# A change to a kernel

A Trainium2 kernel in raw Bass. Each change is traced through the code before it is run; then its result is given, and at the end why.

## The inputs

The reference program's inputs, by name, type and shape:

~~~text
L0_attn_x: float32 [4, 1024, 128]
L0_attn_wq: float32 [1024, 128]
L0_attn_wk: float32 [1024, 128]
L0_attn_wv: float32 [1024, 128]
L0_attn_wo: float32 [128, 1024]
L0_attn_q_norm_w: float32 [1024]
L0_attn_k_norm_w: float32 [1024]
L0_ffn_gamma: float32 [128]
L0_ffn_beta: float32 [128]
L0_ffn_Wg: float32 [8, 128]
L0_ffn_bg: float32 [8]
L0_ffn_W1: float32 [8, 512, 128]
L0_ffn_b1: float32 [8, 512]
L0_ffn_W2: float32 [8, 128, 512]
L0_ffn_b2: float32 [8, 128]
L0_c: float32 [4, 128]
L0_wmod: float32 [128, 768]
L1_attn_Wq: float32 [128, 128]
L1_attn_bq: float32 [128]
L1_attn_Wk: float32 [128, 128]
L1_attn_bk: float32 [128]
L1_attn_Wv: float32 [128, 128]
L1_attn_bv: float32 [128]
L1_attn_Wo: float32 [128, 128]
L1_attn_bo: float32 [128]
L1_ffn_ln1_weight: float32 [128]
L1_ffn_ln1_bias: float32 [128]
L1_ffn_ln2_weight: float32 [128]
L1_ffn_ln2_bias: float32 [128]
L1_ffn_qkv_weight: float32 [192, 128]
L1_ffn_proj_weight: float32 [128, 128]
L1_ffn_router_weight: float32 [8, 128]
L1_ffn_moe_w1: float32 [8, 128, 256]
L1_ffn_moe_w2: float32 [8, 256, 128]
L1_c: float32 [4, 128]
L1_wmod: float32 [128, 768]
~~~

## The kernel

This version passes the check below. Parts that the changes do not touch are left out, as marked.

~~~python
from contextlib import ExitStack
import numpy as np
import concourse.bass as bass
from concourse import mybir
F32 = mybir.dt.float32
BF16 = mybir.dt.bfloat16
F32R = mybir.dt.float32r
ALU = mybir.AluOpType
ACT = mybir.ActivationFunctionType
AX = mybir.AxisListType
P = 128
B, T, D = 4, 1024, 128
TPB = T // P
NT = B * TPB
CH = 512
NCH = B * T // CH
CPT = CH // P
# ... lines 18 to 24 left out
E = 8
# ... lines 26 to 28 left out
HB = B // 2
# ... lines 30 to 33 left out
ROWS = 2 * PROWS
ZR = 4
# ... lines 36 to 40 left out
QKV2 = H1 * HD1 + 2 * KV2 * HD1
# ... lines 42 to 52 left out
class Core:
    def __init__(self, nc, ctx):
        self.nc, self.ctx = nc, ctx
    def sb(self, name, shape, dt=F32, ctx=None):
        return (ctx or self.ctx).enter_context(self.nc.sbuf_tensor(name, shape, dt))
    def ps(self, name, shape, ctx):
        return ctx.enter_context(self.nc.psum_tensor(name, shape, F32))
    def sems(self, ctx, prefix, *names):
        s = [self.nc.alloc_semaphore(f"{prefix}_{n}") for n in names]
        ctx.callback(self.clear, s)
        return s
# ... lines 64 to 71 left out
class Norm:
    def __init__(self, nc, K, name, src, hat, st):
        self.nc, self.K, self.src, self.hat = nc, K, src, hat
# ... lines 75 to 82 left out
    def statistics(self, dve, b):
        self.moments(dve, b)
        self.aggregate(dve, b)
# ... lines 86 to 97 left out
    def deviation(self, pool, b):
        s = slice(b * TPB, (b + 1) * TPB)
        pool.wait_ge(self.ve_done, b + 1)
        self.nc.gpsimd.tensor_tensor(self.rstd[:, s], self.ve[:, s], self.K.neghalf[:, s], ALU.pow
                                     ).then_inc(self.rs_done, 1)
    def normalised_even(self, act, b):
        act.wait_ge(self.shift_done, b + 1)
        self.even_tiles(act, b, 0)
        self.even_tiles(act, b, 1)
# ... lines 107 to 110 left out
    def normalised_odd(self, dve, b):
        s = slice(b * TPB, (b + 1) * TPB)
        dve.wait_ge(self.rs_done, b + 1)
        self.nc.vector.scalar_tensor_tensor(out=self.shift[:, s], in0=self.mv[:, s, 0], scalar=-1.0,
                                            in1=self.rstd[:, s], op0=ALU.mult, op1=ALU.mult).then_inc(self.shift_done, 1)
        for t in range(b * TPB + 1, (b + 1) * TPB, 2):
            self.nc.vector.tensor_scalar(self.hat[:, t, :], self.src[:, t, :], self.mv[:, t, 0:1],
                                         self.rstd[:, t:t + 1], ALU.subtract, ALU.mult).then_inc(self.hat_odd, 1)
# ... lines 119 to 121 left out
    def turn(self, pe, banks, b):
        for c in range(2 * b, 2 * b + 2):
            self.wait_normalised(pe, (c + 1) * CPT)
            if c >= len(banks):
                pe.wait_ge(self.turn_read, c - len(banks) + 1)
            for t in range(CPT):
                m = self.nc.tensor.transpose(banks[c % len(banks)][:, t, :], self.hat[:, c * CPT + t, :],
                                             self.K.ident[:])
            m.then_inc(self.turned, 1)
    def affine(self, act, banks, b, scale, bias):
        for c in range(2 * b, 2 * b + 2):
            act.wait_ge(self.turned, c + 1)
            self.nc.scalar.activation(self.K.hT[:, c * CH:(c + 1) * CH],
                                      banks[c % len(banks)][:].rearrange("p t d -> p (t d)"),
                                      ACT.Identity, bias=bias, scale=scale).then_inc(self.turn_read, 1)
def double_norm_stage(nc, K, A, name, layer, scale, shift, arrays, before=None):
    with ExitStack() as st:
        hat = K.sb(name + "_hat", [P, NT, D], ctx=st)
        hat2 = K.sb(name + "_hat2", [P, NT, D], ctx=st)
        aff = K.sb(name + "_affine", [P, 2], ctx=st)
# ... lines 142 to 145 left out
        banks = [K.ps(f"{name}_ps{i}", [P, CPT, P], st) for i in range(4)]
        (aff_in, scaled, shifted) = K.sems(st, name, "affine_in", "scaled", "shifted")
        with nc.Block() as block:
            @block.sync
            def _(sp):
                for i, a in enumerate(arrays):
                    sp.dma_start(aff[:, i:i + 1], A[a].rearrange("(p a) -> p a", a=1)).then_inc(aff_in, 16)
                sp.wait_ge(aff_in, 32)
            @block.vector
            def _(dve):
                def first_statistics(b):
                    if b >= B:
                        return
                    if before:
                        before.add(dve, b)
                        before.wait_added(dve, b)
                    N1.statistics(dve, b)
                def modulate(b):
# ... lines 164 to 171 left out
                    nc.vector.tensor_tensor(K.nat[:, b * TPB:(b + 1) * TPB, :], h,
                                            bc(K.mod_rows[:, layer, b, shift - GA, :], 1, TPB), ALU.add
                                            ).then_inc(shifted, 1)
                    dve.wait_ge(shifted, b + 1)
# ... lines 176 to 187 left out
            def _(pool):
                N1.deviation(pool, 0)
                N1.deviation(pool, 1)
                N2.deviation(pool, 0)
                N1.deviation(pool, 2)
                N2.deviation(pool, 1)
                N1.deviation(pool, 3)
                N2.deviation(pool, 2)
                N2.deviation(pool, 3)
            @block.tensor
            def _(pe):
                if before:
                    before.products(pe)
                for b in range(B):
                    N2.turn(pe, banks, b)
            @block.scalar
            def _(act):
                act.wait_ge(aff_in, 32)
                if before:
                    before.turned_out(act, 0, 4)
                N1.normalised_even(act, 0)
                if before:
                    before.turned_out(act, 4, NCH)
                for b in range(B):
                    N2.normalised_even(act, b)
# ... lines 213 to 277 stand in the diff
        cT = K.sb("cT", [P, 2, B], ctx=st)
        wmod = K.sb("wmod", [P, 2, 6 * D], ctx=st)
# ... lines 280 to 289 left out
        N = Norm(nc, K, "n0a", K.x, hat, st)
# ... lines 291 to 294 left out
        banks = [K.ps(f"n0a_ps{i}", [P, CPT, P], st) for i in range(4)]
        (c_in, wn_in, e_done, chain, cols_mm, cols_out, scales, const_set, rows_mm, rows_out, row_chain, rows_stored,
         rows_in, g_mm, *x_in) = K.sems(
# ... lines 298 to 300 left out
        with nc.Block() as block:
            @block.sync
            def _(sp):
# ... lines 304 to 306 left out
                for b in range(B):
                    src = A["L0_attn_x"][b].rearrange("(t p) d -> p t d", p=P)
                    sp.dma_start(K.x[:, b * TPB:(b + 1) * TPB, :], src).then_inc(x_in[b], 16)
                sp.dma_start(K.ident[:], A["identity"]).then_inc(x_in[B], 16)
# ... lines 311 to 363 left out
            def _(pool):
                nc.gpsimd.memset(K.neghalf[:], -0.5).then_inc(const_set, 1)
                pool.wait_ge(const_set, 1)
                for b in range(B):
                    N.deviation(pool, b)
# ... lines 369 to 429 left out
            def _(sp):
                load_weights(sp)
            @block.gpsimd
            def _(pool):
                fill(pool)
# ... lines 435 to 525 left out
def window_attention_stage(nc, K, A, gram, hq, hk, M, N1, N2, aff_in):
    with ExitStack() as st:
# ... lines 528 to 539 left out
        (w_in, filled, cleared) = K.sems(st, "win0", "w_in", "filled", "rows_cleared")
# ... lines 541 to 553 left out
        FILLS = ROWS // P // ZR
# ... lines 555 to 574 left out
        tp = K.ps("probsT_ps", [P, 4, P], st)
        op = K.ps("o_ps", [P, 4, BLK], st)
        wp = [K.ps(f"wo_ps{i}", [P, CPT, D], st) for i in range(2)]
# ... lines 578 to 586 left out
        PER = GRP * PAIRS
# ... lines 588 to 598 left out
        place = {unit: n for n, unit in enumerate(units)}
# ... lines 600 to 606 left out
        with nc.Block() as block:
# ... lines 608 to 805 left out
            def _(dve):
# ... lines 807 to 820 left out
                def routed(g):
                    b, at = routed_at(g)
# ... lines 823 to 861 left out
                def residual(b):
                    dve.wait_ge(wo_mm, PAIRS * (b + 1))
                    for i in range(2):
                        xs = K.x[:, b * TPB + i * CPT:b * TPB + (i + 1) * CPT, :]
                        v.tensor_tensor(xs, xs, wp[i][:], ALU.add).then_inc(x_added, 1)
# ... lines 867 to 894 left out
            def _(pool):
                M.constants(pool)
                for g in range(G):
# ... lines 898 to 910 left out
                    b, at = routed_at(g)
# ... lines 912 to 936 left out
class RouteBeside:
    B_ = B - 1
    def __init__(self, nc, K, M, N1, N2):
        self.nc, self.K, self.M, self.N1, self.N2 = nc, K, M, N1, N2
    def buffers(self, st):
        K = self.K
        self.bank = [K.ps(f"n0b_ps{i}", [P, CPT, P], st) for i in range(2)]
        (self.turned, self.turn_out, self.scaled, self.shifted) = K.sems(
            st, "n0b", "turned", "turn_out", "scaled", "shifted")
        logits, counts = (x[:].rearrange("p t d -> p (t d)") for x in self.bank)
# ... lines 947 to 950 left out
        v, K, M, N1, N2, b = self.nc.vector, self.K, self.M, self.N1, self.N2, self.B_
# ... lines 952 to 980 left out
        t_, K, M, N2, b = self.nc.tensor, self.K, self.M, self.N2, self.B_
# ... lines 982 to 999 left out
    def scalar(self, act, j):
        a, K, M, b = self.nc.scalar, self.K, self.M, self.B_
# ... lines 1002 to 1005 left out
        elif j == 6:
            for i in range(2):
                act.wait_ge(self.turned, i + 1)
                a.activation(K.hT[:, (2 * b + i) * CH:(2 * b + i + 1) * CH],
                             self.bank[i][:].rearrange("p t d -> p (t d)"), ACT.Identity,
                             bias=M.affine[:, 1:2], scale=M.affine[:, 0:1]).then_inc(self.turn_out, 1)
# ... lines 1012 to 1018 left out
        M, N1, N2, b = self.M, self.N1, self.N2, self.B_
# ... lines 1020 to 1027 left out
class ScatterBeside:
    def __init__(self, M, N):
        self.M, self.N = M, N
# ... lines 1031 to 1038 left out
    def gpsimd(self, pool, block_begun):
        for n in range(4 * TPB):
            block_begun(n + 1)
# ... lines 1042 to 1048 stand in the diff
        self.SUMS = {min(j + 1, NBK): c for c, j in enumerate(steps)}
        self.nc, self.K, self.name, self.M, self.layer, self.N, self.last = nc, K, name, M, layer, N, last
    def buffers(self, st):
        K, name = self.K, self.name
        self.yg = K.sb(name + "_yg", [P, HB * TPB, 2, D], ctx=st)
        (self.first, self.summed, self.gated, self.added, *self.got) = K.sems(
            st, name, "first", "summed", "gated", "added", *(f"gathered{c}" for c in range(2 * HB)))
    def gather(self, first, last, block_begun):
        for n in range(first, last):
            t, c = divmod(n, 2)
            if n % self.per_block == 0:
                block_begun(1 + n // self.per_block)
# ... lines 1061 to 1066 stand in the diff
            c = self.SUMS[j]
            for t in range(c * CPT, (c + 1) * CPT):
# ... lines 1069 to 1072 left out
            gate = K.mod_rows[:, self.layer, c * CPT // TPB, GB - GA, :]
# ... lines 1074 to 1076 left out
            v.tensor_tensor(K.x[:, ts, :], K.x[:, ts, :], yg[:, ts, 0, :], ALU.add).then_inc(self.added, 1)
        if self.N is not None:
            if j in (12, 20):
                b = (12, 20).index(j)
                dve.wait_ge(self.added, 2 * b + 2)
                self.N.statistics(dve, b)
            if j in (15, 22):
                self.N.normalised_odd(dve, (15, 22).index(j))
    def tensor(self, pe, j):
        pass
    def scalar(self, act, j):
# ... lines 1088 to 1091 left out
                self.nc.scalar.activation(self.yg[:, t, 0, :], self.yg[:, t, 0, :], ACT.Copy,
                                          scale=self.M.weight[:, 0, t:t + 1]).then_inc(self.first, 1)
# ... lines 1094 to 1099 stand in the diff
        self.gather(3 * TPB, 4 * TPB, block_begun)
        self.last(pool, self)
class RoutedExperts:
    def __init__(self, nc, K, A, name, F, blocks, biased, router, bias, renormalise, st):
        self.nc, self.K, self.A, self.name, self.F = nc, K, A, name, F
        self.blocks, self.biased, self.router_in, self.bias_in = blocks, biased, router, bias
        self.renormalise = renormalise
        self.affine = K.sb(name + "_affine", [P, 2], ctx=st)
        self.slot = K.sb(name + "_slot", [P, 2, NT], mybir.dt.uint32, ctx=st)
        self.weight = K.sb(name + "_weight", [P, 2, NT], ctx=st)
        self.table = K.sb(name + "_table", [P, 2, NBKP], mybir.dt.int32, ctx=st)
    def router_buffers(self, st):
        K, name = self.K, self.name
        self.wg = K.sb(name + "_wg", [P, E], ctx=st)
        self.bg = K.sb(name + "_bg", [P, E], ctx=st)
        self.low = K.sb(name + "_lower", [P, E * E], ctx=st)
        self.before = K.sb(name + "_before", [P, P], ctx=st)
        self.ones = K.sb(name + "_ones", [P, P], ctx=st)
# ... lines 1118 to 1136 left out
        self.rel = K.sb(name + "_rel", [P, HB, 2, TPB], ctx=st)
        self.base_f = K.sb(name + "_base", [P, 2, TPB], ctx=st)
        (self.router_loaded, self.ones_set, self.logit_mm, self.shifted, self.exped, self.chose, self.prefixed,
         self.counted, self.placed, self.chain, self.scattered, self.final) = K.sems(
# ... lines 1141 to 1150 stand in the diff
        self.over = K.sb(name + "_over", [P, E, STEPS_OF], ctx=st)
        self.nb = K.sb(name + "_nb", [P, 3, E], ctx=st)
        self.le = K.sb(name + "_le", [P, NBK, E], ctx=st)
        self.tf = K.sb(name + "_tf", [P, NBK], ctx=st)
    def load_router(self, sp, A):
        loads = [(self.wg[:], self.router_in), (self.low[:], A["lower"]), (self.before[:], A["before"]),
                 (self.steps[:], A["steps"].partition_broadcast(P))]
        if self.bias_in is not None:
            loads.append((self.bg[:], self.bias_in.partition_broadcast(P)))
        for dst, src in loads:
            sp.dma_start(dst, src).then_inc(self.router_loaded, 16)
        sp.wait_ge(self.router_loaded, 16 * len(loads))
    def constants(self, pool):
        g = self.nc.gpsimd
        g.memset(self.ones[:], 1.0).then_inc(self.ones_set, 1)
        g.memset(self.keep[:], 1.0).then_inc(self.ones_set, 1)
        pool.wait_ge(self.ones_set, 2)
        g.memset(self.keep[:, :, 0:1], 0.0).then_inc(self.ones_set, 1)
    def wait_router(self, eng):
        eng.wait_ge(self.router_loaded, 16 * (4 + (self.bias_in is not None)))
# ... lines 1171 to 1191 stand in the diff
        ins.then_inc(self.chain, 1)
        dve.wait_ge(self.chain, self.n)
    def shift_logits(self, dve, b, src=None):
        v = self.nc.vector
        if b == 0:
# ... lines 1197 to 1203 stand in the diff
        self.step(dve, v.tensor_reduce(self.mx[:], src, AX.X, ALU.max))
        v.tensor_tensor(self.lg[:], src, bc(self.mx[:], 2, E), ALU.subtract).then_inc(self.shifted, 1)
    def exponentials(self, act, b):
        act.wait_ge(self.shifted, b + 1)
        self.nc.scalar.activation(self.ex[:], self.lg[:], ACT.Exp).then_inc(self.exped, 1)
# ... lines 1209 to 1242 left out
    def choose(self, dve, b):
        self.probabilities(dve, b)
        self.compare(dve)
        self.order(dve)
        self.weights(dve, b)
    def place(self, dve, b, before=None):
        v, step = self.nc.vector, self.step
        dve.wait_ge(self.prefixed, b + 1)
        if b % HB:
# ... lines 1252 to 1256 left out
            dve.wait_ge(self.ones_set, 3)
        flat = "p e t -> p (e t)"
# ... lines 1259 to 1265 stand in the diff
        v.tensor_reduce(self.rel[:, b % HB], self.picked[:], AX.X, ALU.add).then_inc(self.placed, 1)
    def totals(self, act, b):
        act.wait_ge(self.prefixed, b + 1)
# ... lines 1269 to 1275 stand in the diff
        marks, number = self.steps[:, 0:STEPS_OF], self.steps[:, STEPS_OF:]
        blocks, first, upto = (self.nb[:, i, :] for i in range(3))
        passed, expert = self.le[:], self.tf[:]
        dve.wait_ge(self.placed, (part + 1) * HB)
        total = self.cum[:, (part + 1) * HB - 1, :, TPB]
# ... lines 1281 to 1294 left out
        dve.wait_ge(self.final, (part + 1) * HB)
# ... lines 1296 to 1299 left out
    def scatter(self, pool, N, b, first, last):
        pool.wait_ge(self.final, b + 1)
        N.wait_normalised(pool, (b + 1) * TPB)
        for t in range(b * TPB + first, b * TPB + last):
            for c in range(2):
                self.nc.gpsimd.indirect_dma_start(
                    self.K.moe_rows, bass.IndirectOffsetOnAxis(ap=self.slot[:, c, t:t + 1], axis=0), N.hat[:, t, :], None
                ).then_inc(self.scattered, 16)
# ... lines 1308 to 1316 left out
    def wait_scattered(self, pool, batches):
        pool.wait_ge(self.scattered, 16 * 2 * TPB * batches)
XB, WBUF, YB = 6, 6, 8
# ... lines 1320 to 1322 left out
    _, values = nc.values_load_multi_w_load_instructions(table[:, j:j + n], engines=(engine,), min_val=0, max_val=top)
    return zip(range(j, j + n), values)
def block_stage(nc, K, name, M, gelu, layer, part, beside):
    F = M.F
# ... lines 1327 to 1329 left out
    with ExitStack() as st:
# ... lines 1331 to 1338 left out
        yp = K.ps(name + "_yps", [P, CH], st)
# ... lines 1340 to 1343 left out
        x_in, w_in, stored = moved[:XB], moved[XB:XB + WBUF], moved[XB + WBUF:]
        with nc.Block() as block:
            @block.gpsimd
            def _(pool):
                beside.gpsimd(pool, lambda j: pool.wait_ge(turned, min(j, NBK)))
# ... lines 1349 to 1365 left out
            def _(pe):
                def turn(j):
                    pe.wait_ge(x_in[j % XB], 16 * (j // XB + 1))
                    if j >= 1:
                        pe.wait_ge(x_out, j)
                    for a in range(H):
                        m = nc.tensor.transpose(xp[:, a * P:(a + 1) * P], xi[:, j % XB, a, :], K.ident[:])
                    m.then_inc(turned, 1)
# ... lines 1374 to 1422 left out
            def _(dve):
# ... lines 1424 to 1440 left out
                def residual(i):
# ... lines 1442 to 1466 left out
            def _(pool):
                for t in range(NT // 2):
                    for c in range(2):
                        slot = M.slot[:, c, NT // 2 + t:NT // 2 + t + 1]
                        nc.gpsimd.indirect_dma_start(
                            yg[:, t, c, :], None, K.moe_rows, bass.IndirectOffsetOnAxis(ap=slot, axis=0)
                        ).then_inc(got[t // CPT], 16)
# ... lines 1474 to 1498 left out
            def _(sp):
                for c in range(NCH // 2, NCH):
                    sp.wait_ge(added, c - NCH // 2 + 1)
                    store_chunk(sp, K, out, c, stored)
                sp.wait_ge(stored, 16 * NCH // 2)
# ... lines 1504 to 1516 left out
def gather_qkv_stage(nc, K, A, M, N, v_nat, parts_dram, load_quad):
    with ExitStack() as st:
# ... lines 1519 to 1534 left out
        banks = [K.ps(f"n1a_ps{i}", [P, CPT, P], st) for i in range(4)]
        with nc.Block() as block:
# ... lines 1537 to 1623 left out
            def _(dve):
                v = nc.vector
                def combine(c):
# ... lines 1627 to 1637 left out
                    v.tensor_tensor(K.x[:, ts, :], K.x[:, ts, :], yg[:, own, 0, :], ALU.add).then_inc(added, 1)
# ... lines 1639 to 1652 left out
                dve.wait_ge(w_in, 16 * 6)
                v.tensor_copy(bqs[:, 1:2], bqk[:, 1:2])
                v.tensor_scalar(bqs[:, 0:1], bqk[:, 0:1], HD1 ** -0.5, None, ALU.mult).then_inc(b_s, 1)
                for b in range(B):
# ... lines 1657 to 1661 left out
                    if HB <= b + 1 < B:
                        combine(2 * b + 3)
                        dve.wait_ge(added, 2 * (b + 1 - HB) + 2)
# ... lines 1665 to 1669 left out
def full_attention_stage(nc, K, A, wo, M):
    parts = nc.dram_tensor("qk_parts_dram", [2, 3, P, B * T], BF16, kind="Internal").ap()
    mdram = nc.dram_tensor("neg_max_dram", [2, 3, 2 * TPB * P], BF16, kind="Internal").ap()
    with ExitStack() as st:
# ... lines 1674 to 1677 left out
        (ops_set,) = K.sems(st, "att1z", "operands_set")
        flat = "p a h t -> p (a h t)"
        def load(eng, sem, ring, batch, quad, halves=(0, 1)):
            for m in halves:
                row = m * HALF
                for i, (dst, order) in enumerate(((qs, Q_PART), (ks, K_PART))):
                    for slot, part in enumerate(order):
                        first = quad * 32 + m * 16
                        src = parts[i, part, first:first + 16, batch * T:(batch + 1) * T]
                        eng.dma_start(dst[row + slot * HD1:row + (slot + 1) * HD1, ring],
                                      src.rearrange("(h d) t -> d h t", d=HD1)).then_inc(sem, 16)
                eng.dma_start(qs[row + MROW:row + MROW + 3, ring], qs[row + MROW + 3:row + MROW + 6, ring]
# ... lines 1690 to 1711 stand in the diff
        pr = K.sb("probs1", [P, 2, 4, CH], ctx=st)
        osb = K.sb("o_sb", [P, 2, CH], ctx=st)
# ... lines 1714 to 1718 left out
        s1 = [K.ps(f"s1_ps{i}", [P, T], st) for i in range(2)]
        s2 = [K.ps(f"s2_ps{i}", [P, CH], st) for i in range(3)]
# ... lines 1721 to 1725 left out
        HU = UNITS // 2
        AHEAD = HU + 8
# ... lines 1728 to 1738 left out
        def max_done_at(k):
            h, last = divmod(AHEAD + 2 * k, HU)
# ... lines 1741 to 1751 left out
        place = {use: r for r, use in enumerate(uses)}
# ... lines 1753 to 1759 left out
        with nc.Block() as block:
# ... lines 1761 to 1809 left out
            def _(pe):
                def first_pass(u, c):
# ... lines 1812 to 1816 left out
                    mm = nc.tensor.matmul(s1[u % 2][:, c * CH:(c + 1) * CH],
# ... lines 1818 to 1940 left out
class GatedProjection:
    def __init__(self, nc, K, name, w_in, bias_in, st):
        self.nc, self.K, self.w_in, self.bias_in = nc, K, w_in, bias_in
        self.w = K.sb(name + "_w", [P, D], ctx=st)
        self.bias = K.sb(name + "_bias", [P, D], ctx=st)
        self.wg = K.sb(name + "_w_gated", [P, B, D], ctx=st)
        self.bg = K.sb(name + "_bias_gated", [P, B, D], ctx=st)
        (self.loaded, self.gated, self.turned, self.t_out, self.y_mm, self.added) = K.sems(
            st, name, "w_in", "gated", "turned", "turned_out", "y_mm", "added")
        self.name = name
    def buffers(self, st):
        K, name = self.K, self.name
        self.aT = K.sb(name + "_aT", [P, NCH, CH], ctx=st)
        self.tp = [K.ps(f"{name}_tps{i}", [P, CPT, P], st) for i in range(2)]
        self.yp = [K.ps(f"{name}_yps{i}", [P, CPT, D], st) for i in range(2)]
    def load(self, sp):
        sp.dma_start(self.w[:], self.w_in).then_inc(self.loaded, 16)
        sp.dma_start(self.bias[:], self.bias_in.partition_broadcast(P)).then_inc(self.loaded, 16)
    def gate(self, pool):
        g = self.nc.gpsimd
        pool.wait_ge(self.loaded, 32)
        for b in range(B):
            ga = self.K.mod_rows[:, 1, b, GA - GA, :]
            g.tensor_tensor(self.wg[:, b, :], self.w[:], ga, ALU.mult).then_inc(self.gated, 1)
# ... lines 1965 to 1968 left out
    def products(self, pe):
        pe_, K = self.nc.tensor, self.K
        for c in range(NCH + 1):
            if c < NCH:
                if c >= 2:
                    pe.wait_ge(self.t_out, c - 1)
                for t in range(CPT):
                    m = pe_.transpose(self.tp[c % 2][:, t, :], K.nat[:, c * CPT + t, :], K.ident[:])
                m.then_inc(self.turned, 1)
            if c >= 1:
                k = c - 1
                b = k * CH // T
                pe.wait_ge(self.t_out, k + 1)
                if k >= 2:
                    pe.wait_ge(self.added, k - 1)
# ... lines 1984 to 1987 left out
    def turned_out(self, act, first, last):
        for c in range(first, last):
            act.wait_ge(self.turned, c + 1)
            self.nc.scalar.copy(self.aT[:, c, :], self.tp[c % 2][:].rearrange("p t d -> p (t d)")
                                ).then_inc(self.t_out, 1)
    def add(self, dve, b):
        for c in range(2 * b, 2 * b + 2):
            dve.wait_ge(self.y_mm, c + 1)
            h = self.K.x[:, c * CPT:(c + 1) * CPT, :]
# ... lines 1997 to 2003 stand in the diff
    R = H1 // KV2
    with ExitStack() as st:
        w = K.sb("x_wT", [P, QKV2], ctx=st)
        wp = K.sb("x_projT", [P, D], ctx=st)
        q = K.sb("x_q", [P, NT, QW], ctx=st)
        k = K.sb("x_k", [P, NT, KW], ctx=st)
        vv = K.sb("x_v", [P, NT, KW], ctx=st)
        pd = K.sb("x_prod", [P, 2, TPB, QW], ctx=st)
        at = K.sb("x_attended", [P, 2, TPB, QW], ctx=st)
        aT = K.sb("x_attendedT", [P, 4, CH], ctx=st)
# ... lines 2014 to 2066 stand in the diff
                        nc.scalar.copy(vv[:, t2, :], y[:, :, QW + KW:QKV2]).then_inc(qkv_out, 1)
                def exponentials(s):
                    act.wait_ge(below_max, s + 1)
                    row = sc[:, first[s]:first[s] + s + 1, :]
                    nc.scalar.activation(row, row, ACT.Exp, scale=HD1 ** -0.5).then_inc(exped, 1)
                def turned_out(s):
                    for c in (2 * s, 2 * s + 1):
# ... lines 2074 to 2090 stand in the diff
                return bc(ap.rearrange("p t (g d) -> p (t g) d", d=HD1), 2, R)
            def tiles(s):
                return slice(s * TPB, (s + 1) * TPB)
            @block.vector
            def _(dve):
# ... lines 2096 to 2102 left out
                def scores(s):
                    dve.wait_ge(qkv_out, (s + 1) * TPB // 2)
# ... lines 2105 to 2120 left out
                def weighted(s):
# ... lines 2122 to 2131 left out
                    if s >= 2:
                        dve.wait_ge(turned, 2 * (s - 1))
# ... lines 2134 to 2142 left out
                    r.then_inc(attended, 1)
                def residual(s):
                    for c in (2 * s, 2 * s + 1):
# ... lines 2146 to 2163 stand in the diff
        K.x = K.sb("x", [P, NT, D])
        K.nat = K.sb("nat", [P, NT, D])
        K.hT = K.sb("hT", [P, B * T])
        K.mod_cols = K.sb("mod_cols", [P, 2, 6, B])
        K.mod_rows = K.sb("mod_rows", [P, 2, B, 6 - GA, D])
        K.ident = K.sb("ident", [P, P])
        K.neghalf = K.sb("neghalf", [P, NT])
        K.moe_rows = nc.dram_tensor("moe_rows", [ROWS, D], F32, kind="Internal").ap()
        with ExitStack() as st:
            M = RoutedExperts(nc, K, A, "moe0", F0, A["L0_ffn_blocks"], True, A["L0_ffn_WgT"], A["L0_ffn_bg"], True, st)
            with ExitStack() as s1:
# ... lines 2175 to 2181 left out
                M.table_buffers(s1)
                (aff_in,) = K.sems(s1, "n0bw", "affine_in")
                window_attention_stage(nc, K, A, gram, hq, hk, M, N1, N2, aff_in)
                block_stage(nc, K, "moe0b", M, ACT.Gelu, 0, 0, RouteBeside(nc, K, M, N1, N2))
# ... lines 2186 to 2198 stand in the diff
                for c in range(NCH // 2):
                    pool.wait_ge(beside.added, c + 1)
                    store_chunk(pool, K, out, c, stored)
                pool.wait_ge(stored, 16 * NCH // 2)
            block_stage(nc, K, "moe1c", M, ACT.Gelu_apprx_tanh, 1, 1, GatherBeside(nc, K, "moe1h", M, 1, 2, None, store_first))
            gather_stage(nc, K, "moe1g", M, 1, out)
def constants():
# ... lines 2206 to 2215 left out
    before = (np.arange(P)[:, None] < np.arange(P)[None, :]).astype(np.float32)
# ... lines 2217 to 2227 left out
def kernel(**inputs):
# ... lines 2229 to 2232 left out
    data = {n: _np.asarray(inputs[n]) for n in AS_IS}
    for n, of in TURNED.items():
        data[n] = _np.swapaxes(_np.asarray(inputs[of]), -1, -2)
# ... lines 2236 to 2247 left out
    arrays, A = {}, {}
    for n, a in data.items():
        a = _np.ascontiguousarray(a)
        arrays[f"in_{n}"] = a
        A[n] = nc.dram_tensor(f"in_{n}", a.shape, _mybir.dt.from_np(a.dtype), kind="ExternalInput").ap()
# ... lines 2253 to 2256 left out
~~~

## The check

Each version is built for the chip and then run in the instruction-level simulator with its race detector on. The run must end, and the outputs must be finite and agree with the reference within bounds. A version can fail by a data race, a semaphore race, a deadlock, NaN or inf, wrong values, a read of memory that it has not written, or a refusal by the build. The simulator fills memory that was never written with NaN and refuses most reads of bytes that still belong to an earlier tile.

## Change 1, to the kernel above

~~~diff
--- before.py
+++ after.py
@@ -213,65 +213,6 @@
                     if b + 1 < B:
                         N1.normalised_even(act, b + 1)
                     N2.affine(act, banks, b, aff[:, 0:1], aff[:, 1:2])
-def last_norm_stage(nc, K, A, name, arrays, M, N):
-    with ExitStack() as st:
-        aff = M.affine
-        M.router_banks(st)
-        M.table_buffers(st)
-        banks = [K.ps(f"{name}_ps{i}", [P, CPT, P], st) for i in range(4)]
-        (aff_in,) = K.sems(st, name + "w", "affine_in")
-        with nc.Block() as block:
-            @block.sync
-            def _(sp):
-                for i, a in enumerate(arrays):
-                    sp.dma_start(aff[:, i:i + 1], A[a].rearrange("(p a) -> p a", a=1)).then_inc(aff_in, 16)
-                sp.wait_ge(aff_in, 32)
-                M.load_router(sp, A)
-            @block.vector
-            def _(dve):
-                N.statistics(dve, 0)
-                N.statistics(dve, 1)
-                N.normalised_odd(dve, 0)
-                N.statistics(dve, 2)
-                N.normalised_odd(dve, 1)
-                N.statistics(dve, 3)
-                for b in range(B):
-                    M.shift_logits(dve, b)
-                    M.choose(dve, b)
-                    if b + 2 < B:
-                        N.normalised_odd(dve, b + 2)
-                    M.place(dve, b)
-                    if b % HB == HB - 1:
-                        M.tabulate(dve, b // HB)
-            @block.gpsimd
-            def _(pool):
-                M.constants(pool)
-                for b in range(B):
-                    N.deviation(pool, b)
-                for b in range(HB):
-                    M.scatter(pool, N, b, 0, TPB)
-                M.wait_scattered(pool, HB)
-            @block.tensor
-            def _(pe):
-                for b in range(B):
-                    N.turn(pe, banks, b)
-                    M.logits(pe, N, b)
-                    if b >= 1:
-                        M.prefix(pe, b - 1)
-                M.prefix(pe, B - 1)
-            @block.scalar
-            def _(act):
-                act.wait_ge(aff_in, 32)
-                N.normalised_even(act, 0)
-                N.normalised_even(act, 1)
-                N.affine(act, banks, 0, aff[:, 0:1], aff[:, 1:2])
-                for b in range(B):
-                    if b + 1 < B:
-                        N.affine(act, banks, b + 1, aff[:, 0:1], aff[:, 1:2])
-                    M.exponentials(act, b)
-                    if b + 2 < B:
-                        N.normalised_even(act, b + 2)
-                    M.totals(act, b)
 def start_stage(nc, K, A, gram):
     rows_dram = nc.dram_tensor("mod_rows_dram", [2 * B * 6 * D], F32, kind="Internal").ap()
     with ExitStack() as st:
@@ -1042,7 +983,8 @@
             self.M.scatter_one(pool, self.N, HB + n // (2 * TPB), n % (2 * TPB))
         self.M.wait_scattered(pool, B)
 class GatherBeside:
-    def __init__(self, nc, K, name, M, layer, per_block, N=None, last=None):
+    def __init__(self, nc, K, name, M, layer, per_block, N=None, last=None, between=None):
+        self.between = between
         self.per_block = per_block
         steps = [(c + 1) * 2 * CPT // per_block + 2 for c in range(2 * HB)]
         self.PRODUCTS = {min(j, NBK - 1): c for c, j in enumerate(steps)}
@@ -1061,6 +1003,8 @@
             self.nc.gpsimd.indirect_dma_start(
                 self.yg[:, t, c, :], None, self.K.moe_rows,
                 bass.IndirectOffsetOnAxis(ap=self.M.slot[:, c, t:t + 1], axis=0)).then_inc(self.got[t // CPT], 16)
+            if self.between is not None and n % 4 == 3:
+                self.between(self.pool, n // 4)
     def vector(self, dve, j):
         v, K, M, yg = self.nc.vector, self.K, self.M, self.yg
         if j in self.SUMS:
@@ -1094,6 +1038,7 @@
         if self.N is not None and j in (16, 22):
             self.N.normalised_even(act, (16, 22).index(j))
     def gpsimd(self, pool, block_begun):
+        self.pool = pool
         self.gather(0, 3 * TPB, block_begun)
         if self.N is not None:
             self.N.deviation(pool, 0)
@@ -1141,10 +1086,11 @@
             st, name + "r", "router_in", "ones_set", "logit_mm", "shifted", "exp", "chosen", "prefix_mm", "counted", "placed",
             "chain", "scattered", "final")
         self.n = 0
-    def router_banks(self, st):
+    def router_banks(self, st, n=2):
         K, name = self.K, self.name
-        self.lp = [K.ps(f"{name}_logits_ps{i}", [P, CH // E, E], st) for i in range(2)]
-        self.cp = [K.ps(f"{name}_counts_ps{i}", [P, 2, CH // 2], st) for i in range(2)]
+        self.banks_of = n
+        self.lp = [K.ps(f"{name}_logits_ps{i}", [P, CH // E, E], st) for i in range(n)]
+        self.cp = [K.ps(f"{name}_counts_ps{i}", [P, 2, CH // 2], st) for i in range(n)]
     def table_buffers(self, st):
         K, name = self.K, self.name
         self.pairs = K.sb(name + "_pairs", [P, E * E], ctx=st)
@@ -1171,21 +1117,21 @@
     def logits(self, pe, N, b):
         pe.wait_ge(N.turn_read, 2 * b + 2)
         self.wait_router(pe)
-        if b >= 2:
-            pe.wait_ge(self.shifted, b - 1)
+        if b >= self.banks_of:
+            pe.wait_ge(self.shifted, b - self.banks_of + 1)
         for t in range(TPB):
             k = b * TPB + t
-            m = self.nc.tensor.matmul(self.lp[b % 2][:, t, :], self.K.hT[:, k * P:(k + 1) * P], self.wg[:],
+            m = self.nc.tensor.matmul(self.lp[b % self.banks_of][:, t, :], self.K.hT[:, k * P:(k + 1) * P], self.wg[:],
                                       start=True, stop=True)
         m.then_inc(self.logit_mm, 1)
     def prefix(self, pe, b):
         pe.wait_ge(self.chose, b + 1)
         pe.wait_ge(self.ones_set, 1)
-        if b >= 2:
-            pe.wait_ge(self.placed, b - 1)
+        if b >= self.banks_of:
+            pe.wait_ge(self.placed, b - self.banks_of + 1)
         rhs = self.chosen[:].rearrange("p t e -> p (t e)")
-        self.nc.tensor.matmul(self.cp[b % 2][:, 0, 0:TPB * E], self.before[:], rhs, start=True, stop=True)
-        self.nc.tensor.matmul(self.cp[b % 2][:, 1, 0:TPB * E], self.ones[:], rhs, start=True, stop=True
+        self.nc.tensor.matmul(self.cp[b % self.banks_of][:, 0, 0:TPB * E], self.before[:], rhs, start=True, stop=True)
+        self.nc.tensor.matmul(self.cp[b % self.banks_of][:, 1, 0:TPB * E], self.ones[:], rhs, start=True, stop=True
                               ).then_inc(self.prefixed, 1)
     def step(self, dve, ins):
         self.n += 1
@@ -1197,7 +1143,7 @@
             self.wait_router(dve)
             self.step(dve, v.tensor_copy(self.lowb[:], self.low[:]))
         dve.wait_ge(self.logit_mm, b + 1)
-        src = self.lp[b % 2][:, 0:TPB, :] if src is None else src
+        src = self.lp[b % self.banks_of][:, 0:TPB, :] if src is None else src
         if self.bias_in is not None:
             self.step(dve, v.tensor_tensor(self.lg[:], src, bc(self.bg[:], 1, TPB), ALU.add))
             src = self.lg[:]
@@ -1259,7 +1205,7 @@
         step(dve, v.tensor_tensor_scan(self.cum[:, b].rearrange(flat), self.keep[:].rearrange(flat),
                                        self.tot[:, b % 2].rearrange(flat), 0.0, ALU.mult, ALU.add))
         if before is None:
-            before = self.cp[b % 2][:, 0, 0:TPB * E].rearrange("p (t e) -> p t e", e=E)
+            before = self.cp[b % self.banks_of][:, 0, 0:TPB * E].rearrange("p (t e) -> p t e", e=E)
         step(dve, v.tensor_tensor(self.slots[:], before, self.cum[:, b, :, 0:TPB].rearrange("p e t -> p t e"),
                                   ALU.add))
         step(dve, v.tensor_tensor(self.picked[:], bc(self.slots[:], 1, 2), self.hot[:, b % HB], ALU.mult))
@@ -1269,7 +1215,7 @@
         if b >= 2:
             act.wait_ge(self.placed, b - 1)
         self.nc.scalar.copy(self.tot[:, b % 2, :, 1:],
-                            self.cp[b % 2][:, 1, 0:TPB * E].rearrange("p (t e) -> p e t", e=E)
+                            self.cp[b % self.banks_of][:, 1, 0:TPB * E].rearrange("p (t e) -> p e t", e=E)
                             ).then_inc(self.counted, 1)
     def tabulate(self, dve, part):
         v, step = self.nc.vector, self.step
@@ -1690,22 +1636,22 @@
                               ).then_inc(sem, 16)
         LOADS = 16 * 2 * (2 * len(Q_PART) + 1)
         FILLS = 5
-        def set_up(pool, part):
+        def fill_operand(pool, k):
+            part, n = divmod(k, FILLS)
             g, ring = nc.gpsimd, slice(2 * part, 2 * part + 2)
             fills = ((qs[:, ring].rearrange(flat).bitcast(F32), 0.0),
                      (ks[32:64, ring].rearrange(flat), 1.0), (ks[96:128, ring].rearrange(flat), 1.0), (va[:, part].rearrange("p t h c -> p (t h c)"), 0.0),
                      (va[:, part, :, :, HD1:HD1 + 1].rearrange("p t h c -> p (t h) c"), 1.0))
-            for n, (dst, value) in enumerate(fills):
-                g.memset(dst, value).then_inc(ops_set, 1)
-                pool.wait_ge(ops_set, FILLS * part + n + 1)
+            g.memset(*fills[n]).then_inc(ops_set, 1)
+            pool.wait_ge(ops_set, k + 1)
         sm = dict(zip(ATT_SEMS, K.sems(st, "att1", *ATT_SEMS)))
         def clear_operands(pool, beside):
             beside.N.deviation(pool, 1)
-            set_up(pool, 0)
-            set_up(pool, 1)
+            for k in range(2 * TPB // 2, 2 * FILLS):
+                fill_operand(pool, k)
         with ExitStack() as s1:
             N = Norm(nc, K, "n1a", K.x, K.nat, s1)
-            beside = GatherBeside(nc, K, "moe0h", M, 0, 2, N, clear_operands)
+            beside = GatherBeside(nc, K, "moe0h", M, 0, 2, N, clear_operands, fill_operand)
             block_stage(nc, K, "moe0c", M, ACT.Gelu, 0, 1, beside)
             gather_qkv_stage(nc, K, A, M, N, v_nat, parts,
                              lambda sp, quad: load(sp, sm[f"loaded{quad}"], quad, 0, quad))
@@ -1997,7 +1943,7 @@
             self.nc.vector.tensor_tensor(h, h, self.yp[c % 2][:], ALU.add).then_inc(self.added, 1)
     def wait_added(self, eng, b):
         eng.wait_ge(self.added, 2 * (b + 1))
-def cross_attention_stage(nc, K, A):
+def cross_route_stage(nc, K, A, M, N):
     QW, KW = H1 * HD1, KV2 * HD1
     first = [sum(range(s + 1)) for s in range(B)]
     NP = first[-1] + B
@@ -2014,53 +1960,89 @@
         sc = K.sb("x_scores", [P, NP, TPB * H1], ctx=st)
         mx = K.sb("x_max", [P, B, TPB * H1], ctx=st)
         sm = K.sb("x_sum", [P, B, TPB * H1], ctx=st)
-        yp = [K.ps(f"x_ps{i}", [P, CH], st) for i in range(4)]
-        tp = [K.ps(f"x_tps{i}", [P, CPT, P], st) for i in range(2)]
+        M.table_buffers(st)
+        aff = M.affine
+        yp = [K.ps(f"x_ps{i}", [P, CH], st) for i in range(2)]
+        tp = K.ps("x_tps", [P, CPT, P], st)
         op = [K.ps(f"x_ops{i}", [P, CPT, D], st) for i in range(2)]
+        turn_bank = [K.ps("n1d_ps", [P, CPT, P], st)]
+        M.router_banks(st, 1)
         (w_in, wp_in, mm, qkv_out, below_max, exped, attended, turned, t_out, p_mm, added, score, chain) = K.sems(
             st, "cross", "w_in", "proj_in", "qkv_mm", "qkv_out", "below_max", "exp", "attended", "turned",
             "turned_out", "proj_mm", "added", "score", "chain")
+        (aff_in,) = K.sems(st, "n1dw", "affine_in")
         with nc.Block() as block:
             @block.sync
             def _(sp):
                 sp.dma_start(w[:], A["L1_ffn_qkvT"]).then_inc(w_in, 16)
                 sp.dma_start(wp[:], A["L1_ffn_projT"]).then_inc(wp_in, 16)
+                for i, a in enumerate(("L1_ffn_ln2_weight", "L1_ffn_ln2_bias")):
+                    sp.dma_start(aff[:, i:i + 1], A[a].rearrange("(p a) -> p a", a=1)).then_inc(aff_in, 16)
+                M.load_router(sp, A)
+                sp.wait_ge(aff_in, 32)
+            @block.gpsimd
+            def _(pool):
+                M.constants(pool)
+                N.deviation(pool, 0)
+                N.deviation(pool, 1)
+                N.deviation(pool, 2)
+                N.deviation(pool, 3)
+                for b in range(HB):
+                    M.scatter(pool, N, b, 0, TPB)
+                M.wait_scattered(pool, HB)
             @block.tensor
             def _(pe):
-                pe.wait_ge(w_in, 16)
-                for n in range(NT // 2):
-                    if n >= 4:
-                        pe.wait_ge(qkv_out, n - 3)
-                    for i in range(2):
-                        t = 2 * n + i
-                        m = nc.tensor.matmul(yp[n % 4][:, i * QKV2:(i + 1) * QKV2], K.hT[:, t * P:(t + 1) * P], w[:],
-                                             start=True, stop=True)
-                    m.then_inc(mm, 1)
-                pe.wait_ge(wp_in, 16)
-                for c in range(NCH + 1):
-                    if c < NCH:
-                        pe.wait_ge(attended, c // 2 + 1)
+                def projections(s):
+                    for n in range(s * TPB // 2, (s + 1) * TPB // 2):
+                        if n >= 2:
+                            pe.wait_ge(qkv_out, n - 1)
+                        for i in range(2):
+                            t = 2 * n + i
+                            m = nc.tensor.matmul(yp[n % 2][:, i * QKV2:(i + 1) * QKV2], K.hT[:, t * P:(t + 1) * P],
+                                                 w[:], start=True, stop=True)
+                        m.then_inc(mm, 1)
+                def output_products(s):
+                    for c in (2 * s, 2 * s + 1):
+                        pe.wait_ge(attended, s + 1)
+                        if c >= 1:
+                            pe.wait_ge(t_out, c)
+                        for t in range(CPT):
+                            m = nc.tensor.transpose(tp[:, t, :], at[:, s % 2, c % 2 * CPT + t, :], K.ident[:])
+                        m.then_inc(turned, 1)
+                        pe.wait_ge(t_out, c + 1)
                         if c >= 2:
-                            pe.wait_ge(t_out, c - 1)
+                            pe.wait_ge(added, c - 1)
                         for t in range(CPT):
-                            m = nc.tensor.transpose(tp[c % 2][:, t, :], at[:, c // 2 % 2, c % 2 * CPT + t, :],
-                                                    K.ident[:])
-                        m.then_inc(turned, 1)
-                    if c >= 1:
-                        d = c - 1
-                        pe.wait_ge(t_out, d + 1)
-                        if d >= 2:
-                            pe.wait_ge(added, d - 1)
-                        for t in range(CPT):
-                            m = nc.tensor.matmul(op[d % 2][:, t, :], aT[:, d % 4, t * P:(t + 1) * P], wp[:],
+                            m = nc.tensor.matmul(op[c % 2][:, t, :], aT[:, c % 4, t * P:(t + 1) * P], wp[:],
                                                  start=True, stop=True)
                         m.then_inc(p_mm, 1)
+                def router(s):
+                    N.turn(pe, turn_bank, s)
+                    M.logits(pe, N, s)
+                pe.wait_ge(w_in, 16)
+                projections(0)
+                projections(1)
+                projections(2)
+                pe.wait_ge(wp_in, 16)
+                output_products(0)
+                projections(3)
+                output_products(1)
+                router(0)
+                output_products(2)
+                M.prefix(pe, 0)
+                router(1)
+                output_products(3)
+                M.prefix(pe, 1)
+                router(2)
+                router(3)
+                M.prefix(pe, 2)
+                M.prefix(pe, 3)
             @block.scalar
             def _(act):
                 def projections_out(s):
                     for n in range(s * TPB // 2, (s + 1) * TPB // 2):
                         act.wait_ge(mm, n + 1)
-                        y = yp[n % 4][:, 0:2 * QKV2].rearrange("p (t c) -> p t c", t=2)
+                        y = yp[n % 2][:, 0:2 * QKV2].rearrange("p (t c) -> p t c", t=2)
                         t2 = slice(2 * n, 2 * n + 2)
                         nc.scalar.copy(q[:, t2, :], y[:, :, 0:QW])
                         nc.scalar.copy(k[:, t2, :], y[:, :, QW:QW + KW])
@@ -2074,17 +2056,39 @@
                         act.wait_ge(turned, c + 1)
                         if c >= 4:
                             act.wait_ge(p_mm, c - 3)
-                        nc.scalar.copy(aT[:, c % 4, :], tp[c % 2][:].rearrange("p t d -> p (t d)")
+                        nc.scalar.copy(aT[:, c % 4, :], tp[:].rearrange("p t d -> p (t d)")
                                        ).then_inc(t_out, 1)
+                def affine(s):
+                    N.affine(act, turn_bank, s, aff[:, 0:1], aff[:, 1:2])
+                act.wait_ge(aff_in, 32)
                 projections_out(0)
-                for s in range(B):
-                    if s + 1 < B:
-                        projections_out(s + 1)
-                    if s >= 2:
-                        turned_out(s - 2)
-                    exponentials(s)
-                turned_out(B - 2)
-                turned_out(B - 1)
+                projections_out(1)
+                exponentials(0)
+                projections_out(2)
+                exponentials(1)
+                turned_out(0)
+                projections_out(3)
+                exponentials(2)
+                turned_out(1)
+                N.normalised_even(act, 0)
+                affine(0)
+                exponentials(3)
+                M.exponentials(act, 0)
+                turned_out(2)
+                N.normalised_even(act, 1)
+                M.totals(act, 0)
+                affine(1)
+                turned_out(3)
+                N.normalised_even(act, 2)
+                M.exponentials(act, 1)
+                M.totals(act, 1)
+                affine(2)
+                N.normalised_even(act, 3)
+                M.exponentials(act, 2)
+                affine(3)
+                M.totals(act, 2)
+                M.exponentials(act, 3)
+                M.totals(act, 3)
             def grouped(ap):
                 return ap.rearrange("p t (g r d) -> p (t g) r d", r=R, d=HD1)
             def shared(ap):
@@ -2146,18 +2150,40 @@
                         dve.wait_ge(p_mm, c + 1)
                         h = K.nat[:, c * CPT:(c + 1) * CPT, :]
                         v.tensor_tensor(h, h, op[c % 2][:], ALU.add).then_inc(added, 1)
+                def finish(s):
+                    residual(s)
+                    dve.wait_ge(added, 2 * (s + 1))
+                    N.statistics(dve, s)
                 scores(0)
                 scores(1)
                 weighted(0)
                 scores(2)
+                finish(0)
                 weighted(1)
+                N.normalised_odd(dve, 0)
                 scores(3)
-                residual(0)
+                M.shift_logits(dve, 0)
+                finish(1)
                 weighted(2)
-                residual(1)
+                N.normalised_odd(dve, 1)
+                M.choose(dve, 0)
+                finish(2)
+                M.place(dve, 0)
                 weighted(3)
-                residual(2)
-                residual(3)
+                N.normalised_odd(dve, 2)
+                M.shift_logits(dve, 1)
+                M.choose(dve, 1)
+                M.place(dve, 1)
+                M.tabulate(dve, 0)
+                finish(3)
+                N.normalised_odd(dve, 3)
+                M.shift_logits(dve, 2)
+                M.choose(dve, 2)
+                M.place(dve, 2)
+                M.shift_logits(dve, 3)
+                M.choose(dve, 3)
+                M.place(dve, 3)
+                M.tabulate(dve, 1)
 def build(nc, A, out):
     with ExitStack() as ctx:
         K = Core(nc, ctx)
@@ -2186,13 +2212,12 @@
             wo = GatedProjection(nc, K, "wo1", A["L1_attn_WoT"], A["L1_attn_bo"], st)
             full_attention_stage(nc, K, A, wo, M)
             double_norm_stage(nc, K, A, "n1b", 1, CB, SB, ("L1_ffn_ln1_weight", "L1_ffn_ln1_bias"), before=wo)
-        cross_attention_stage(nc, K, A)
         with ExitStack() as st:
             M = RoutedExperts(nc, K, A, "moe1", F1, A["L1_ffn_blocks"], False, A["L1_ffn_routerT"], None, False, st)
             with ExitStack() as s1:
                 M.router_buffers(s1)
                 N = Norm(nc, K, "n1d", K.nat, K.sb("n1d_hat", [P, NT, D], ctx=s1), s1)
-                last_norm_stage(nc, K, A, "n1d", ("L1_ffn_ln2_weight", "L1_ffn_ln2_bias"), M, N)
+                cross_route_stage(nc, K, A, M, N)
                 block_stage(nc, K, "moe1b", M, ACT.Gelu_apprx_tanh, 1, 0, ScatterBeside(M, N))
             (stored,) = K.sems(st, "moe1o", "stored")
             def store_first(pool, beside):
~~~

### Trace

1. Hunks in diff order.
- `last_norm_stage` is removed, with its four `banks`, `aff_in` and block-end barrier.
- `GatherBeside.__init__` gains `between`; `gather` calls it at `n % 4 == 3`; `gpsimd` sets `self.pool`.
- `router_banks(st, n=2)` sets `banks_of`; `logits`, `prefix`, `shift_logits`, `place`, `totals` index `lp`/`cp` by it; the `shifted` wait in `logits` and the `placed` wait in `prefix` follow it.
- `set_up` becomes `fill_operand(pool, k)` on `qs`, `ks`, `va`, `ops_set`; `clear_operands` runs the remaining k.
- `cross_route_stage`: `yp` 4→2, `tp` 2→1, new `turn_bank`, `router_banks(st, 1)`, `table_buffers`, `aff_in`; new orders on all five engines.
- `build` calls it inside `s1`.

2. Fills. Gathers cover n = 0..31 (`3 * TPB` = 24, then to 32). `n % 4 == 3` gives n = 3, 7, …, 31, so k = 0..7. `range(2 * TPB // 2, 2 * FILLS)` is `range(8, 10)`. Each k = 0..9 occurs once, in order, and `pool.wait_ge(ops_set, k + 1)` matches one increment each; the total stays 10. k = 3 (zero `va`) completes before k = 4 (ones column). `self.pool` is set before the first `gather`. The `moe1h` call passes `store_first` as `last`, so `between` is None there. The count is consistent.

3. `banks_of`. Is it set for the layer-0 router? `RouteBeside` uses its own banks and `src`/`before` arguments; any layer-0 call to `router_banks`, `logits` or `totals` lies in lines left out. Where `lp` or `cp` is used, `router_banks` has run and set `banks_of`.

4. PSUM. Each tile is 512 fp32 per partition, one bank: `yp` 2, `tp` 1, `op` 2, `turn_bank` 1, `lp` 1, `cp` 1 = 8. The Trainium skill (PSUM — Partial Sum Buffer) gives 8 banks per partition, so it fits exactly. SBUF: the cross buffers now live beside `n1d_hat` (16 KiB) and the router buffers; `H1` and `NBK` are left out, so no total can be formed.

5. `yp`, `tp`, `op`. Projection n waits `qkv_out >= n - 1`, so copy-out n−2 of the same bank has ended (n = 2 waits 1, n = 15 waits 14). Transposes of chunk c wait `t_out >= c`, the copy of c−1 out of the single `tp`. The products wait `t_out >= c + 1` and `added >= c - 1`. With `len(banks)` = 1, `turn` waits `turn_read >= c` for c ≥ 1. These close.

6. `K.hT` is now both the projection input and the output of `affine(s)`. `affine(0)` writes columns 0..1023. The scalar engine has passed `act.wait_ge(mm, 16)` in `projections_out(3)` before it, so all projection reads are done. `logits` waits `turn_read >= 2b + 2`. `K.nat` statistics follow `dve.wait_ge(added, 2 * (s + 1))`, which replaces the removed stage barrier.

7. `cp` with one bank. `prefix(b)` waits `placed >= b`; `place(b-1)` read `cp[:, 0]` before its `placed` increment. `totals(b-1)` reads `cp[:, 1]` on the scalar engine; its ordering before `place` (a `counted` wait) lies in lines left out. `lp`: `logits(b)` waits `shifted >= b`, the last read of the bank.

8. Deadlock trace, early part. Vector: `scores(0..2)` need `qkv_out` 4, 8, 12, which `projections_out(0..2)` supply; `weighted(0)` follows `exponentials(0)`. `finish(0)` needs `p_mm` 2 from `output_products(0)`, which needs `attended >= 1` and `turned_out(0)`. Scalar reaches `turned_out(0)` after `exponentials(1)` (`below_max >= 2`, from `scores(1)`). `weighted(1)`, `normalised_odd(0)` (pool `deviation(0)`) proceed. `scores(3)` needs `qkv_out` 16: `projections(3)` follows `output_products(0)`, and `projections_out(3)` follows `turned_out(0)`. It proceeds.

9. `M.shift_logits(dve, 0)` waits `logit_mm >= 1`. The tensor engine needs `output_products(1)` first: `attended >= 2` holds; c = 2 waits `added >= 1`, c = 3 `added >= 2`, both from `finish(0)`; `turned_out(1)` follows `exponentials(2)` (`scores(2)` done). `router(0)` needs `normalised_even(0)` (`shift_done >= 1`, given) and `affine(0)`. All precede any blocked wait, so logits 0 arrive.

10. Middle part. Vector: `finish(1)` (`p_mm` 4 holds), `weighted(2)` (`turned >= 2`), `normalised_odd(1)`, `choose(0)` after `M.exponentials(act, 0)`, which follows `exponentials(3)` (`below_max >= 4` given). `finish(2)` needs `output_products(2)`: `attended >= 3`, `added >= 3, 4` hold; `turned_out(2)` is next on scalar. `place(0)` needs `prefix(0)` (`chose >= 1`) and possibly `totals(0)`, which follows `normalised_even(1)` (`shift_done >= 2` holds). `weighted(3)` waits `turned >= 4`, met. `normalised_odd(2)` proceeds.

11. `M.shift_logits(dve, 1)` needs `router(1)`: `affine(1)` follows `totals(0)`; `shifted >= 1` holds. Passes. `M.choose(dve, 1)` needs `M.exponentials(act, 1)`, behind `turned_out(3)` and `normalised_even(2)`. `turned_out(3)` needs `output_products(3)`: `attended >= 4` holds, `added >= 5, 6` from `finish(2)` hold, and `p_mm >= 3, 4` hold. `shift_done >= 3` holds. Then `prefix(1)` (`placed >= 1`), `totals(1)`, `place(1)`, `tabulate(0)`, `finish(3)` and `normalised_odd(3)` proceed.

12. Last part. Tensor: `router(2)`, `router(3)`, `prefix(2)`, `prefix(3)`. `logits(3)` waits `shifted >= 3`, given by `shift_logits(2)`, which needs only `logits(2)`. `router(3)` needs `normalised_even(3)` (`shift_done >= 4`) and `affine(3)`, behind `M.exponentials(act, 2)` (`shifted >= 3`); none needs `prefix(2)`. Vector `choose(2)`, then `place(2)` gets `prefix(2)`; `totals(2)` follows `affine(3)`. Batch 3 ends likewise. Pool: `scatter` waits `final`, from `tabulate(0)`, after all deviations. No cycle appears in printed lines.

13. Single router buffers. `ex`: `M.exponentials(act, b+1)` waits `shifted >= b + 2`, issued on vector after `choose(b)`. `chosen`: `choose(b+1)` follows `place(b)`, which waited `prefixed >= b + 1`. `lg`: rewritten by `shift_logits(b+1)` after `choose(b)`, which consumed the exponentials. `aff` is read after `act.wait_ge(aff_in, 32)`; `wg` after `wait_router`.

14. `at` and `aT`. `weighted(s)` waits `turned >= 2 * (s - 1)`, the transposes of batch s−2, unchanged. `aT[c % 4]` is guarded by `p_mm >= c - 3`. The three copies out of `yp` run on one engine with the increment on the last, while the next writer now arrives two trips later and still waits on that increment. The vector `chain` of the cross stage and `M.chain` are separate semaphores.

15. Weighing. No printed line shows a fault. The open risks are the SBUF total (step 4) and the unseen ordering of `totals` against the single `cp` bank (step 7). The riskiest new access is the overwrite of `K.hT` by `affine(0)`, closed by `act.wait_ge(mm, n + 1)` reaching 16 in `projections_out(3)`. The version is expected to pass; a refusal for space is the likeliest alternative.

Verdict before the run: it passes the check (chance of passing: 66 in 100).

### Result

The version failed with a data race.

~~~text
RaceCondition: Serialization hazard (Pool instruction with Q7 core 2 writing SBUF partitions 32-47 then Pool instruction with Q7 core 0 writing SBUF partitions 32-47): the earlier instruction is Pool instruction #275 and engine Pool is only synchronized with Pool instructions through #274 when the current instruction issues; two Q7 cores both reading, or both writing, the same 16 SBUF partitions at the same time can corrupt data and hang the Pool engine (seen on trn2 hardware). Make the Pool engine wait for the earlier instruction's completion before it issues the current one.
Earlier instruction:
I-10552 :  PL TensorTensor wait:S[n1a_var_eps]>=1 out=[dt.float32@n1a_rstd_set:[[32, 128], [1, 8]]] in=[dt.float32@n1a_ve_set:[[32, 128], [1, 8]], dt.float32@neghalf_set:[[32, 128], [1, 8]]] op=AluOpType.pow  update:S[n1a_rstd]++1
Current instruction:
I-10567 :  PL Memset out=[dt.bfloat16@k_stack_set+266240:[[8192, 32], [1, 4096]]] mode=Const constant=16256  update:S[att1z_operands_set]++1
~~~

## Trying a fix

The earlier instruction is `N.deviation(pool, 0)`: its `n1a_rstd` write starts at partition 0, so core 2 serves partitions 32-47. The current one is a fill of `ks[32:64, ring]`: its output starts at partition 32, so core 0 serves those partitions. `gather(0, 3 * TPB)` runs fills k = 0..5; then comes the deviation, and n = 27 calls k = 6, part 1's first `ks` fill. `fill_operand` waits only after its memset, so #275 is not awaited. The added `between` call sets this off; before, the full-partition `qs` fill and its wait stood between. A repair must make Pool wait for the deviation's `rs_done`. `gpsimd` is the one place where the two meet; in `clear_operands`, k = 8 starts at partition 0 and needs no wait.

~~~diff
--- before.py
+++ after.py
@@ -1043,4 +1043,5 @@
         if self.N is not None:
             self.N.deviation(pool, 0)
+            pool.wait_ge(self.N.rs_done, 1)
         self.gather(3 * TPB, 4 * TPB, block_begun)
         self.last(pool, self)
~~~

Only `deviation` is seen to raise `rs_done`, once per batch, so a count of 1 means that batch 0's power has completed; `deviation(pool, 1)` comes after the wait. The k = 6 memset then issues behind a finished Pool instruction. No deadlock is added, since the wait needs only Pool's own instruction, already issued. The main risk is a fault in the later cross and router stage that this race hid; its waits close in the printed lines, so a pass is likelier. Chance of passing: 80 in 100.

The patched version passed the check.

The pass confirms that the added wait closes the fault and that the later cross and router stage hid no second one on this run; the patched version was not run on a chip. The patch cures the fault: Pool is held until `rstd` for batch 0 is written. It also holds back gathers 24 to 27, which did not need the wait: fills k = 6 and k = 7 (`ks[96:128, ring]`) must come after the deviation has completed, and one wait just before k = 6 would serve both. The try's "must" is too strict: a Pool wait on a full-width fill issued after the deviation, as in the old order, is also a repair. The try also says that the waits of the cross and router stage close in the printed lines, but the order of the readers of the single `cp` bank rests on lines left out (step 7).

## Why change 1 failed

The deciding rule comes from the message: two Q7 cores must not both read, or both write, the same 16 partitions at once, even where, as here, the writes go to different tensors. The Trainium skill (GPSIMD Engine Reference) agrees that consecutive Pool instructions are no barrier between the cores. Before the change, the `pool.wait_ge(ops_set, ...)` after the full-width `qs` fill supplied the order. The message reports corruption and hangs on trn2.

The trace in hindsight. Step 2 counted k = 0..9 and the `ops_set` values correctly, then closed with "The count is consistent." It never laid out the Pool stream, so it missed that `self.N.deviation(pool, 0)` falls between n = 23 and n = 27. It checked only each fill's own trailing wait, which cannot hold back the memset in front of it.

The printed code showed both halves: `deviation` ends in `.then_inc(self.rs_done, 1)` with no Pool wait after it, and `fills[1]` is `ks[32:64, ring]`, which starts off partition 0.

Step 15's "No printed line shows a fault" was therefore false. It also named the wrong access as the riskiest: the overwrite of `K.hT` was closed as it said, and the fault lay in the re-interleaved fills. Its two open risks, SBUF space and the single `cp` bank, stand unchanged in the patched version, so neither failed the check.

To carry over. When GpSimd instructions are re-interleaved, write out the Pool stream. The cores are counted from an operand's start partition, so wherever the start partition changes from one Pool compute instruction to a later one, in either direction, different cores can serve the same partitions. Where both write those partitions, or both read them, even in different tensors, check that Pool has waited for the earlier instruction to complete.
